# A change to a kernel

A Trainium2 kernel in raw Bass. Each change is traced through the code before it is run; then its result is given, and at the end why.

## The kernel

This version passes the check below. Parts that the changes do not touch are left out, as marked.

~~~python
from contextlib import ExitStack
import concourse.bass as bass
from concourse import mybir
F32 = mybir.dt.float32
F32R = mybir.dt.float32r
BF16 = mybir.dt.bfloat16
I32 = mybir.dt.int32
U8 = mybir.dt.uint8
ALU = mybir.AluOpType
ACT = mybir.ActivationFunctionType
AX = mybir.AxisListType.X
P = 128
LOWEST = -3.4028234663852886e38
SIGN = -2147483648
def wait(e, sem, value):
    if not isinstance(value, int) or value > 0:
        e.wait_ge(sem, value)
def wait_apart(e, sem, value, passed):
    e.wait_ge(sem, value)
    if not isinstance(value, int):
        e.sem_inc(passed, 1)
def cond_block(nc, x, s_in, cond, w_emb, b_emb, g_norm, w_qkv, g_q, g_k, w_out, out, ctx):
    B, N, D = x.shape
    T = N // P
    KT = D // P
    DH = g_q.shape[0]
    HEADS = D // DH
    PAIRS = HEADS // 2
    TOPK = 10240
    STEPS = 32
    WARM = 8
    WIDE = 256
    SHARE = 7 * (N // 2)
    EPS = 1e-6
    HALF = N // 2
    CHUNK = T * N // 4
    NC = B * KT
    assert T == 8 and KT == 8 and PAIRS == 8 and HALF == 512 and DH == 64
    def sem(name):
# ... lines 40 to 51 stand in the diff
    identr = sb("identr", [P, P], F32R)
    ident = identr[:].bitcast(F32)
    allp = sb("allp", [P, P])
    mz = sb("mz", [P, 2, DH + T], F32R)
    mx2 = sb("mx2", [P, 2, T, 2])
    paramsT = sb("paramsT", [P, NC + 24])
    gain = sb("gain", [P, 2 * KT, B])
    s_sb = sb("s_sb", [P, B, T])
    small = {n: sb(n, [P, w]) for n, w in dict(
# ... lines 61 to 72 left out
    inner = ExitStack()
    xh = inner.enter_context(nc.sbuf_tensor("xh", [P, KT, N], F32R))
    xl = inner.enter_context(nc.sbuf_tensor("xl", [P, 2, KT, P], F32R))
    heads_t = inner.enter_context(nc.sbuf_tensor("heads_t", [P, N], F32))
    ph = inner.enter_context(nc.sbuf_tensor("ph", [P, 3, N], F32R))
    pl = inner.enter_context(nc.sbuf_tensor("pl", [P, 3, N], F32R))
    wl = inner.enter_context(nc.sbuf_tensor("wl", [P, KT, 3, P], F32R))
    vh = inner.enter_context(nc.sbuf_tensor("vh", [P, 2, T, 2, DH + 1], F32R))
    vl = inner.enter_context(nc.sbuf_tensor("vl", [P, 2, T, 2, DH + 1], F32R))
    sB0 = inner.enter_context(nc.sbuf_tensor("sB0", [P, 4, N], F32R))
    sA0 = inner.enter_context(nc.sbuf_tensor("sA0", [P, 4, N], F32R))
    sB1 = inner.enter_context(nc.sbuf_tensor("sB1", [P, 4, N], F32R))
    sA1 = inner.enter_context(nc.sbuf_tensor("sA1", [P, 4, N], F32R))
    inner.close()
    sA, sB = [sA0, sA1], [sB0, sB1]
    inner = ExitStack()
    wemb_v = inner.enter_context(nc.sbuf_tensor("wemb", [P, KT, 2 * N], F32))
    inner.enter_context(nc.sbuf_tensor("below_wf", [P, N], F32))
    wf = inner.enter_context(nc.sbuf_tensor("wf", [P, KT, 3, P], F32))
# ... lines 92 to 97 stand in the diff
    x67 = inner.enter_context(nc.sbuf_tensor("x67", [P, 2, N], F32))
    inner.enter_context(nc.sbuf_tensor("below_xtmp", [P, N], F32))
    xtmp = inner.enter_context(nc.sbuf_tensor("xtmp", [P, 6, HALF], F32))
    pf = inner.enter_context(nc.sbuf_tensor("pf", [P, 3, N], F32))
    inner.close()
    inner = ExitStack()
    inner.enter_context(nc.sbuf_tensor("below_xlo", [P, KT * N + 3 * N], F32))
    xlo = inner.enter_context(nc.sbuf_tensor("xlo", [P, 6, HALF], F32R))
    inner.enter_context(nc.sbuf_tensor("below_xlo2", [P, 2 * N], F32))
    xlo2 = inner.enter_context(nc.sbuf_tensor("xlo2", [P, 2, HALF], F32R))
    inner.close()
# ... lines 109 to 122 left out
    def full_at(k):
        return xtmp[:, k, :] if k < 6 else pf[:, 2, (k - 6) * HALF:(k - 5) * HALF]
# ... lines 125 to 128 left out
    w_full, w_high, w_low = (a[:].rearrange("p k s c -> p (k s c)") for a in (wf, wh, wl))
    tb = otok[:].rearrange("p t c -> p (t c)")
    mask = xr[1][:].rearrange("p a n -> p (a n)").bitcast(BF16)
    ones = stage[:].rearrange("p a n -> p (a n)").bitcast(BF16)[:, 0:HALF]
# ... lines 133 to 138 left out
    cond_rows = pf[0:B, 0:2, :]
    xres, yout = pf[:, 0, :], pf[:, 1, :]
    pst = ctx.enter_context(nc.psum_tensor("pst", [P, 4, HALF], F32))
    ppv = ctx.enter_context(nc.psum_tensor("ppv", [P, 2, HALF], F32))
    pax = ctx.enter_context(nc.psum_tensor("pax", [P, 2, HALF], F32))
    paxr = pax[:].bitcast(F32R)
    d_par, d_wemb, d_gqk, d_s, d_tb, d_w, d_wo = (
        sem(n) for n in ("d_par", "d_wemb", "d_gqk", "d_s", "d_tb", "d_w", "d_wo"))
    d_key = [sem(f"d_key{t}") for t in range(T)]
    d_xin = [sem(f"d_xin{t}") for t in range(2)]
    d_x67 = [sem(f"d_x67{t}") for t in range(2)]
    d_x1 = [sem(f"d_x1{t}") for t in range(2)]
    d_res = [sem(f"d_res{t}") for t in range(2)]
    d_y = [sem(f"d_y{t}") for t in range(2)]
    c_pool, c_cst, c_par, c_parT, c_cnd, c_rows, c_cndT = (
        sem(n) for n in ("c_pool", "c_cst", "c_par", "c_parT", "c_cnd", "c_rows", "c_cndT"))
    k_max, k_key, k_exp, k_diag = sem("k_max"), sem("k_key"), sem("k_exp"), sem("k_diag")
    passed = sem("passed")
    y_mask, y_act, y_sum, y_up = sem("y_mask"), sem("y_act"), sem("y_sum"), sem("y_up")
    z_init, z_cnt, z_sum, z_tot, z_up = (sem(n) for n in ("z_init", "z_cnt", "z_sum", "z_tot", "z_up"))
    f_dve, f_tri, f_x1, f_sq, f_rs, f_xr, f_xt, f_ev = (
        sem(n) for n in ("f_dve", "f_tri", "f_x1", "f_sq", "f_rs", "f_xr", "f_xt", "f_ev"))
    a_qkv, a_sq, a_v, a_ss, a_rs, a_hi, a_lo, a_tr, a_ev, a_row, a_zero, a_g, a_qk = (
        sem(n) for n in ("a_qkv", "a_sq", "a_v", "a_ss", "a_rs", "a_hi", "a_lo", "a_tr", "a_ev", "a_row",
                         "a_zero", "a_g", "a_qk"))
    m_s, m_mx, m_cb, m_row, m_ev = (sem(n) for n in ("m_s", "m_mx", "m_cb", "m_row", "m_ev"))
    t_st, t_eh, t_ex, t_lo, t_pv, t_mv, t_tk, t_rl, t_on, t_ot, t_oe = (
        sem(n) for n in ("t_st", "t_eh", "t_ex", "t_lo", "t_pv", "t_mv", "t_tk", "t_rl", "t_on", "t_ot", "t_oe"))
    o_wi, o_mm, o_add = sem("o_wi"), sem("o_mm"), sem("o_add")
    d_ost, d_oe = sem("d_ost"), sem("d_oe")
# ... lines 169 to 174 stand in the diff
    oT_scr = nc.dram_tensor("oT_scr", [D, N], F32, kind="Internal").ap()
# ... lines 176 to 181 stand in the diff
    out_v = out.rearrange("b (p t) n -> b p t n", t=T)
    wqkv_v = w_qkv.rearrange("(k p) (s i c) -> p k s i c", p=P, s=3, i=PAIRS)
    def qkv_bank(alone, t):
        return ppv[:, 0, :] if alone and t % 2 else pax[:, 0, :]
    def row_banks(hh, alone=False):
        return pax if alone else pst[:, 2:4, :] if hh else pst[:, 0:2, :]
    def evicted(hh):
        return heads_t if hh else ostg
    def max_banks(alone, j):
        return ppv if alone and (j + j // T) % 2 else pax
    early = xhf[:, 0:KT - 1, HALF:N]
    def late(b, t):
        at = heads_t[:] if t % 2 else vhf[:, b % 2].rearrange("p t h d -> p (t h d)")
        return at[:, 0:(KT - 1) * P].rearrange("p (k c) -> p k c", c=P)
    def heads_of(b, k, t):
        if k == KT - 1:
# ... lines 198 to 203 stand in the diff
        def setup(self):
            e = self.e
            e.dma_start(s_sb[:], s_in.rearrange("b (p t) a -> p b (t a)", t=T)).then_inc(d_s, 16)
            self.load_keys(0)
            e.dma_start(params[0:NC, :], cond.rearrange("b (k p) -> (b k) p", p=P)).then_inc(d_par, 16)
            e.dma_start(params[NC:NC + 16, :], b_emb.rearrange("(k p) -> k p", p=P)).then_inc(d_par, 16)
            e.dma_start(params[NC + 16:NC + 24, :], g_norm.rearrange("(k p) -> k p", p=P)).then_inc(d_par, 16)
            e.dma_start(gqk[:, 0, :], g_q.partition_broadcast(P)).then_inc(d_gqk, 16)
            e.dma_start(gqk[:, 1, :], g_k.partition_broadcast(P)).then_inc(d_gqk, 16)
            e.dma_start(wemb_v[:], w_emb.rearrange("(k p) n -> p k n", p=P)).then_inc(d_wemb, 16)
            self.full_w(0)
            e.dma_start(wo[0][:], w_out.rearrange("(k p) n -> p k n", p=P)).then_inc(d_wo, 16)
# ... lines 216 to 218 left out
            e.dma_start(wo_scr, wo[0][:]).then_inc(d_wos, 16)
# ... lines 220 to 225 left out
        def key_tile(self, b, t):
            self.e.dma_start(keys[:, t, :], x_v[b, :, t, :]).then_inc(d_key[t], 16)
        def cond_row(self, b):
            self.e.dma_start(tb[:], cond[b, :].partition_broadcast(P)).then_inc(d_tb, 16)
        def full_w(self, n):
            wait(self.e, d_wst, 32 * n)
            for s in range(3):
                self.e.dma_start(wf[:, :, s, :], wqkv_v[:, :, s, n, :]).then_inc(d_w, 16)
        def keep_w(self, n):
            e = self.e
            e.wait_ge(w_l, 3 * (n + 1))
            e.dma_start(w_scr[n, :, 0, :], w_high.bitcast(F32)).then_inc(d_wst, 16)
            e.dma_start(w_scr[n, :, 1, :], w_low.bitcast(F32)).then_inc(d_wst, 16)
        def load_w(self, i):
            e = self.e
            e.wait_ge(d_wst, 32 * PAIRS)
            e.dma_start(w_high.bitcast(F32), w_scr[i, :, 0, :]).then_inc(d_w2, 16)
            e.dma_start(w_low.bitcast(F32), w_scr[i, :, 1, :]).then_inc(d_w2, 16)
# ... lines 244 to 258 left out
        def keep_tile(self, b, t):
            e = self.e
            e.wait_ge(f_x1, T * b + t + 1)
# ... lines 262 to 267 left out
        def boundary(self, ob, fb, kb):
            e = self.e
            if ob is not None:
                e.wait_ge(t_pv, CST + T * 2 * PAIRS * (ob + 1))
# ... lines 272 to 281 left out
            for t in range(T):
# ... lines 283 to 289 left out
                if fb is not None and t == 0:
                    wait(e, c_cnd, int(ob is None))
# ... lines 292 to 297 left out
            if ob is not None:
                e.wait_ge(o_mm, 2 * T * ob + 10)
# ... lines 300 to 303 left out
            for q in range(10, 2 * T):
# ... lines 305 to 308 left out
                if ob is not None:
                    self.store_half(ob, q)
                    if q == 11:
                        e.wait_ge(o_mm, 2 * T * ob + 12)
# ... lines 313 to 319 left out
        def heads_tile(self, b, t):
            self.e.dma_start(late(b, t), oT_pairs[:, 0:KT - 1, t * P:(t + 1) * P]).then_inc(d_oin[t % 2], 16)
        def residual(self, b, t, c):
            self.e.dma_start(xres[:, c * HALF:(c + 1) * HALF],
                             out_v[b, :, t, c * HALF:(c + 1) * HALF]).then_inc(d_res[c], 16)
        def store_half(self, b, q):
            e, t, c = self.e, q // 2, q % 2
            e.wait_ge(o_add, 2 * T * b + q + 1)
            e.dma_start(out_v[b, :, t, c * HALF:(c + 1) * HALF],
                        yout[:, c * HALF:(c + 1) * HALF]).then_inc(d_y[c], 16)
            if t + 1 < T:
                self.residual(b, t + 1, c)
        def pair(self, b, i, par, search, prep, first):
# ... lines 333 to 343 left out
            if not first:
                for h in range(2):
                    e.wait_ge(t_oe, 2 * (gp - 1) + h + 1)
                    e.dma_start(oT_pairs[:, i - 1, h * HALF:(h + 1) * HALF],
                                ostg[:, h * HALF:(h + 1) * HALF]).then_inc(d_ost, 16)
            if prep:
                for t in range(3, T):
                    self.load_xl(gp + 1, t)
                wait_apart(e, a_qkv, T * (gp + 2), passed)
                if gp + 2 < PAIRS:
# ... lines 354 to 367 stand in the diff
                self.e.wait_ge(d_x1[c], 16 * T // 2 * B)
    class Pool:
        def __init__(self, e):
            self.e = e
        def setup(self):
            e = self.e
            e.memset(spare[:, P:2 * P], 0.0).then_inc(c_pool, 1)
            e.memset(tri(0), 1.0).then_inc(c_pool, 1)
            e.memset(half4[:], -0.5).then_inc(c_pool, 1)
# ... lines 377 to 384 left out
            e.memset(vh[:].bitcast(F32).rearrange("p a t h d -> p (a t h) d")[:, :, DH:DH + 1], 1.0).then_inc(c_one, 1)
            e.memset(vl[:].bitcast(F32).rearrange("p a t h d -> p (a t h) d")[:, :, DH:DH + 1], 0.0).then_inc(c_one, 1)
            e.sem_inc(t_lo, CST)
# ... lines 388 to 394 left out
            e.wait_ge(d_wo, 16)
            for k in range(KT):
                cols = slice(k * P, (k + 1) * P)
                w = e.tensor_tensor(wo[0][:, k, cols], wo[0][:, k, cols], ident, ALU.add)
            w.then_inc(o_wi, 1)
        def split_w(self, n, c):
            e, cols = self.e, slice(c * N, (c + 1) * N)
            e.wait_ge(w_h, 3 * n + c + 1)
            e.tensor_tensor(w_low[:, cols], w_full[:, cols], w_high[:, cols].bitcast(F32),
                            ALU.subtract).then_inc(w_l, 1)
        def low(self, gp, hh, kt):
            e, w = self.e, T * (2 * gp + hh) + kt
            e.wait_ge(t_ex, CST + w + 1)
            e.tensor_tensor(pl[:, w % 3, :], pf[:, w % 3, :], ph[:, w % 3, :].bitcast(F32),
                            ALU.subtract).then_inc(t_lo, 1)
        def keys_tile(self, b, t):
            e, k = self.e, T * b + t
            wait_apart(e, k_key, 3 * k + 3, passed)
            e.affine_select(out=keys[:, t, :], in_=keys[:, t, :], compare_op=ALU.not_equal, fill=LOWEST,
# ... lines 414 to 423 left out
        def feature_low(self, b, g, k):
            e, cols = self.e, slice(g * HALF, (g + 1) * HALF)
            e.wait_ge(f_ev, 2 * KT * b + KT * g + k + 1)
            e.tensor_tensor(low_at(k), full_at(k), xh[:, k, cols].bitcast(F32), ALU.subtract).then_inc(f_lo, 1)
        def boundary(self, ob, fb, kb):
# ... lines 429 to 432 left out
            if ob is not None:
                e.wait_ge(t_pv, CST + T * 2 * PAIRS * fb)
# ... lines 435 to 474 left out
        def prep_tile(self, gp, t, par, alone=True):
            self.prep_scale(gp, t)
            self.prep_parts(gp, t, par, alone)
        def prep_scale(self, gp, t):
            e, u = self.e, T * gp + t
            cols = slice(4 * (t % 2), 4 * (t % 2) + 4)
            qk = qkn[:, t % 2, 0:4]
            wait_apart(e, a_ss, u + 1, passed)
            e.tensor_tensor(rs[:, cols], ss[:, cols], half4[:], ALU.pow).then_inc(a_rs, 1)
            wait_apart(e, a_qk, u + 1, passed)
            e.wait_ge(a_rs, 3 * u + 1)
            e.tensor_tensor(qk, qk, rs[:, cols].unsqueeze(2).broadcast_to([P, 4, DH]), ALU.mult).then_inc(a_rs, 1)
# ... lines 487 to 489 left out
        def prep_parts(self, gp, t, par, alone=True):
            e, u = self.e, T * gp + t
            st, qk, v = stage, qkn[:, t % 2, 0:4], qkn[:, t % 2, 4:6]
            wait(e, a_tr, u)
# ... lines 494 to 497 left out
            e.tensor_tensor(st[:, 0:2, DH:P], qk[:, 0:2, :], st[:, 0:2, 0:DH].bitcast(F32), ALU.subtract)
            e.tensor_tensor(st[:, 2:4, 0:DH], qk[:, 2:4, :], st[:, 2:4, DH:P].bitcast(F32),
                            ALU.subtract).then_inc(a_lo, 1)
            if alone:
                e.wait_ge(a_v, u + 1)
                e.tensor_tensor(vl[:, par, t, :, 0:DH], v, vh[:, par, t, :, 0:DH].bitcast(F32),
                                ALU.subtract).then_inc(a_vs, 1)
        def pair(self, b, i, par, search, prep, first):
# ... lines 506 to 509 left out
            e.wait_ge(t_lo, CST + 2 * T * gp)
            if first:
                if b > 0:
                    e.wait_ge(o_mm, 2 * T * b)
                    ones_col = vh[:].bitcast(F32).rearrange("p a t h d -> p a (t h) d")[:, 1 - par, :, DH:DH + 1]
# ... lines 515 to 519 left out
            if prep:
                e.wait_ge(t_pv, CST + 2 * T * gp)
# ... lines 522 to 525 left out
            self.low(gp, 0, 0)
            if prep:
                self.prep_tile(gp + 1, 0, 1 - par, False)
            self.low(gp, 0, 1)
            self.low(gp, 0, 2)
            if prep:
                self.prep_tile(gp + 1, 1, 1 - par, False)
            for t in range(2, T):
                if prep:
                    self.prep_tile(gp + 1, t, 1 - par, False)
                self.low(gp, (t + 1) // T, (t + 1) % T)
            for t in range(T + 1, 2 * T):
# ... lines 538 to 543 stand in the diff
        def __init__(self, e):
            self.e = e
        def setup(self):
            e = self.e
            for t in range(T):
                self.keys_tile(0, t)
            e.wait_ge(c_pool, 3)
            e.activation(carry[:], half4[:, 0:1], ACT.Copy).then_inc(t_ex, CST)
            e.wait_ge(c_par, 1)
            e.activation(paramsT[:], pax[:, 0, 0:NC + 24], ACT.Copy).then_inc(c_parT, 1)
            for c in range(3):
                self.split_w(0, c)
        def split_w(self, n, c):
            e, cols = self.e, slice(c * N, (c + 1) * N)
            e.wait_ge(d_w, 48 * (n + 1))
            e.activation(w_high[:, cols], w_full[:, cols], ACT.Copy).then_inc(w_h, 1)
        def keys_tile(self, b, t):
            e, k = self.e, T * b + t
            e.wait_ge(k_max, 2 * k + 2)
            e.activation(keys[:, t, :], keys[:, t, :], ACT.Exp, bias=knm[:, t:t + 1],
                         accum_out=kz[:, t:t + 1]).then_inc(k_exp, 1)
        def search_alone(self, b):
            e = self.e
            kv = keys[:].rearrange("p t n -> p (t n)")
# ... lines 568 to 572 left out
            e.activation(cond_rows[:, 0, :], pst[0:B, 2:4, :].rearrange("b a n -> b (a n)"), ACT.Copy)
            e.activation(cond_rows[:, 1, :], ppv[0:B, :, :].rearrange("b a n -> b (a n)"), ACT.Copy).then_inc(c_rows, 1)
        def feature_squares(self, b, t):
            e = self.e
            e.wait_ge(f_x1, T * b + t + 1)
            e.activation(tb, x_at(b, t), ACT.Square, accum_out=ssx[:, t:t + 1]).then_inc(f_sq, 1)
        def feature_rows(self, b, t):
# ... lines 580 to 583 left out
            e.activation(xr[side(b)][:, t % 4, :], x_at(b, t), ACT.Copy,
                         scale=rsx[:, t:t + 1]).then_inc(f_xr, 1)
        def feature_columns(self, b, g, k):
            e = self.e
            e.wait_ge(f_xt, 2 * KT * b + KT * g + k + 1)
            e.activation(xh[:, k, g * HALF:(g + 1) * HALF], ppv[:, k % 2, :], ACT.Identity,
                         scale=gain[:, k, bass.ds(b, 1)], bias=gain[:, KT + k, bass.ds(b, 1)])
            if g:
                e.wait_ge(a_qkv, T * PAIRS * b + 4)
# ... lines 593 to 604 stand in the diff
                self.feature_squares(fb, t)
                self.feature_rows(fb, t)
            if ob is None:
                e.wait_ge(c_cndT, 2)
            for k in range(KT):
                self.feature_columns(fb, 0, k)
                if k == 3:
                    self.feature_squares(fb, 4)
            self.feature_rows(fb, 4)
# ... lines 614 to 623 left out
            if ob is not None:
                e.wait_ge(o_mm, 2 * T * ob + 8)
# ... lines 626 to 629 left out
            if ob is None:
                e.wait_ge(d_wos, 16)
# ... lines 632 to 649 left out
        def rows_below(self, gp, par):
            e, some = self.e, allp[DH:DH + 1, None, :].broadcast_to([1, 2 * T, P])
            for hh, row, done in ((2, -1.0, a_row), (0, 0.0, a_zero)):
                e.activation(sA[par][DH:DH + 1, hh:hh + 2, :].rearrange("p a (t n) -> p (a t) n", t=T), some, ACT.Copy,
                             scale=0.0, bias=row).then_inc(done, 1)
        def search_tot(self, z, bank=0):
            e = self.e
            e.wait_ge(z_sum, z + 1)
            wait(e, z_up, 3 * z)
            e.activation(tot4[:], pax[:, bank, 6 * DH:6 * DH + 4], ACT.Copy, accum_out=tot[:]).then_inc(z_tot, 1)
        def prep_tile(self, gp, par, t, alone=False, z=None):
# ... lines 661 to 665 left out
            wait(e, a_ss, u)
# ... lines 667 to 669 left out
            if not alone:
                e.activation(vh[:, par, t, :, 0:DH], vp, ACT.Copy)
            wait(e, a_lo, u - 1)
            if alone:
                wait(e, a_vs, T * (gp // PAIRS) + t - 1)
                e.activation(qp, bank[:, 0:6 * DH], ACT.Copy).then_inc(a_qk, 1)
                e.activation(vh[:, par, t, :, 0:DH], vp, ACT.Copy).then_inc(a_v, 1)
            else:
                e.activation(qp[:, 0:4 * DH], bank[:, 0:4 * DH], ACT.Copy).then_inc(a_qk, 1)
        def stack_tile(self, gp, par, t):
            e, u = self.e, T * gp + t
            e.wait_ge(a_tr, u + 1)
            src = pax[:, 1, :].rearrange("p (h c) -> p h c", h=4)
            cols = slice(t * P, (t + 1) * P)
            e.activation(sB[par][:, :, cols], src, ACT.Copy)
            e.activation(sA[par][0:DH, 2:4, cols], src[DH:P, 2:4, :], ACT.Copy)
            e.activation(sA[par][0:DH, 0:2, cols], src[0:DH, 0:2, :], ACT.Copy).then_inc(a_ev, 1)
        def max_row(self, gp, par, hh, alone=False):
            e = self.e
            e.wait_ge(m_row, 2 * gp + hh + 1)
            e.activation(sA[par][DH:DH + 1, hh, :],
                         row_banks(hh, alone)[DH:DH + 1, :, :].rearrange("p a b -> p (a b)"), ACT.Copy).then_inc(m_ev, 1)
        def exp(self, gp, hh, kt, b=None):
            e, w = self.e, T * (2 * gp + hh) + kt
            e.wait_ge(t_st, w + 1)
            e.wait_ge(t_pv, CST + w - 2)
            src = pst[:, 2 * (kt % 2):2 * (kt % 2) + 2, :].rearrange("p a b -> p (a b)")
            e.activation(ph[:, w % 3, :], src, ACT.Exp, scale=DH ** -0.5).then_inc(t_eh, 1)
            if b and w % 3 == 0:
                e.wait_ge(o_add, 2 * T * b)
            if b and w % 3 == 1:
                for c in range(2):
                    e.wait_ge(d_y[c], 16 * T * b)
            e.activation(pf[:, w % 3, :], src, ACT.Exp, scale=DH ** -0.5).then_inc(t_ex, 1)
        def out_move(self, gp, hh, stored):
            e, g = self.e, 2 * gp + hh
            e.wait_ge(t_pv, CST + T * (g + 1))
            if hh == 0:
# ... lines 708 to 716 stand in the diff
            z = STEPS * b + 4 * i
            before = [step_before(b, i, t) if search else None for t in range(T)]
            new = b if first else None
            if first:
                e.wait_ge(d_xst, 256 * (b + 1))
            self.exp(gp, 0, 0, new)
            if before[0] is not None:
                self.search_tot(before[0], 1)
            self.max_row(gp, par, 1, not prep)
# ... lines 726 to 728 left out
            if not first and prep:
                self.out_rows(gp - 1, 0)
            self.exp(gp, 0, 2, new)
            if not first:
                self.out_rows(gp - 1, int(prep))
# ... lines 734 to 736 left out
            if not prep:
                self.out_rows(gp - 1, 1)
# ... lines 739 to 751 left out
                self.stack_tile(gp + 1, 1 - par, T - 2)
            self.out_move(gp, 0, (PAIRS - 1) * b + i)
            if search and not prep:
                self.search_tot(z + 1)
            self.exp(gp, 1, 1)
            if prep:
                self.stack_tile(gp + 1, 1 - par, T - 1)
            for t in range(T, 2 * T - 2):
# ... lines 760 to 765 stand in the diff
                self.max_row(gp + 1, 1 - par, 0)
            self.out_move(gp, 1, None)
            if search and not prep:
                self.search_tot(z + 3)
        def finish(self):
            pass
    class Vector:
        def __init__(self, e):
            self.e = e
        def setup(self):
            e = self.e
            e.memset(mz[:].bitcast(F32), 0.0).then_inc(c_cst, 1)
            e.memset(cnt[:], 0.0).then_inc(z_cnt, CST)
            e.memset(kz[:], 0.0).then_inc(t_on, CST)
# ... lines 780 to 784 left out
        def conditioning(self):
# ... lines 786 to 788 left out
            bias = paramsT[:, NC:NC + 16].unsqueeze(2).broadcast_to([P, 16, B])
            e.tensor_tensor(gain[:], pax[:, 1, 0:16 * B].rearrange("p (k b) -> p k b", b=B), bias,
                            ALU.add).then_inc(c_cndT, 1)
            e.wait_ge(c_cndT, 1)
            g = paramsT[:, NC + 16:NC + 24].unsqueeze(2).broadcast_to([P, KT, B])
            e.scalar_tensor_tensor(gain[:, 0:KT, :], gain[:, 0:KT, :], 1.0, g, ALU.add, ALU.mult).then_inc(c_cndT, 1)
        def keys_first(self, b, t):
            e, k, c = self.e, T * b + t, slice(t, t + 1)
            e.wait_ge(d_key[t], 16 * (b + 1))
            e.tensor_reduce(kmx[:, c], keys[:, t, :], axis=AX, op=ALU.max).then_inc(k_max, 1)
            e.wait_ge(k_max, 2 * k + 1)
            e.tensor_scalar(knm[:, c], kmx[:, c], -1.0, None, ALU.mult).then_inc(k_max, 1)
        def keys_last(self, b, t):
            e, k, c = self.e, T * b + t, slice(t, t + 1)
# ... lines 803 to 810 left out
            e.scalar_tensor_tensor(keys[:, t, :], tb[:], kw[:, c], keys[:, t, :], ALU.mult, ALU.mult).then_inc(k_key, 1)
# ... lines 812 to 820 left out
        def search_count(self, z, c):
            e = self.e
            kv = keys[:].rearrange("p t n -> p (t n)")[:, c * CHUNK:(c + 1) * CHUNK]
            e.wait_ge(z_cnt, CST + 4 * z + c)
# ... lines 825 to 836 left out
        def search_alone(self, b):
            e = self.e
            self.search_init(b, True)
            kv = keys[:].rearrange("p t n -> p (t n)")
            for z in range(STEPS):
# ... lines 842 to 854 left out
                wait(e, y_act, z)
                e.tensor_copy(state[:], ahead[:, 0, :])
                e.wait_ge(y_sum, z + 1)
                e.tensor_reduce(tot[:], pst[:, 0, 0:WIDE], axis=AX, op=ALU.add).then_inc(y_up, 1)
# ... lines 859 to 868 left out
        def search_last(self, kv):
# ... lines 870 to 891 left out
            e.tensor_reduce(tot[:], pst[:, 0, 0:WIDE], axis=AX, op=ALU.add).then_inc(y_up, 1)
# ... lines 893 to 899 left out
        def ties(self, b, c):
            e, n = self.e, F_STEPS * b
            kv = keys[:].rearrange("p t n -> p (t n)")
# ... lines 903 to 906 left out
        def ranks(self, b):
# ... lines 908 to 912 left out
            ties = neq
            if b == 0:
                e.copy_predicated(carry[:], acc[:], neq[:]).then_inc(y_up, 1)
                e.wait_ge(y_up, 7 * STEPS + 12)
                ties = carry
            e.scalar_tensor_tensor(r0[:], pre[:], ties[:], reach[:], ALU.subtract, ALU.add).then_inc(f_dve, 1)
            e.wait_ge(f_dve, n + 7)
            e.tensor_scalar(rank[:], r0[:], -1.0, float(TOPK), ALU.mult, ALU.add).then_inc(f_dve, 1)
            e.wait_ge(f_dve, n + 8)
# ... lines 922 to 930 stand in the diff
            if ob is not None:
                self.normalise(PAIRS * ob + PAIRS - 1, 1)
            for c in range(1, 4):
                self.ties(fb, c)
            self.ranks(fb)
            for t in range(T):
                if t == T - 1 and ob is not None:
                    self.prep_sums(gp, 0)
                self.finalise_tile(fb, t)
# ... lines 940 to 961 left out
            for t in range(4, T):
                self.prep_sums(gp, t)
                if kb is not None:
                    for k in ([2], [3, 4], [5, 6], [7])[t - 4]:
                        self.keys_last(kb, k)
                if t == 6:
                    self.add_half(ob, 12)
            self.add_half(ob, 13)
            for j in range(2 * T):
# ... lines 971 to 976 stand in the diff
                e.tensor_copy(carry[:], scn[r][:, N - 1:N]).then_inc(f_dve, 1)
            else:
                e.memset(carry[:], 0.0).then_inc(f_dve, 1)
            wait(e, f_x1, T * b + t)
            e.tensor_scalar(eqm[r][:], keys[:, t, :], thr_f, None, ALU.is_equal).then_inc(f_dve, 1)
            e.wait_ge(f_dve, n + 2)
            e.tensor_tensor_scan(scn[r][:], eqm[r][:], eqm[r][:], carry[:], ALU.add, ALU.max).then_inc(f_dve, 1)
            e.wait_ge(f_dve, n + 3)
            e.scalar_tensor_tensor(eqm[r][:], scn[r][:], rank[:], eqm[r][:], ALU.is_le, ALU.mult).then_inc(f_dve, 1)
# ... lines 986 to 989 left out
            e.scalar_tensor_tensor(x_at(b, t), keys[:, t, :], thr_f, x_at(b, t),
# ... lines 991 to 993 left out
            e.tensor_tensor(x_at(b, t), x_at(b, t), eqm[r][:], ALU.add).then_inc(f_x1, 1)
        def add_half(self, b, q):
# ... lines 996 to 998 left out
            e.wait_ge(o_mm, 2 * T * b + q + 1)
            e.wait_ge(d_res[c], 16 * (T * b + t + 1))
            wait(e, d_y[c], 16 * (T * b + t))
            cols = slice(c * HALF, (c + 1) * HALF)
            e.tensor_tensor(yout[:, cols], pst[:, q % 4, :], xres[:, cols], ALU.add).then_inc(o_add, 1)
        def prep_sums(self, gp, t):
# ... lines 1005 to 1008 left out
            wait(e, a_rs, 3 * u - 5)
            e.tensor_reduce(ss[:, 4 * (t % 2):4 * (t % 2) + 4], sq[:], axis=AX, op=ALU.add).then_inc(a_ss, 1)
        def value_low(self, gp, par, t):
            e, u = self.e, T * gp + t
            e.wait_ge(a_qk, u + 1)
            v = pax[:, 0, 4 * DH:6 * DH].rearrange("p (h d) -> p h d", h=2)
            e.tensor_tensor(vl[:, par, t, :, 0:DH], v, vh[:, par, t, :, 0:DH].bitcast(F32),
                            ALU.subtract).then_inc(a_v, 1)
        def row_max(self, gp, j, alone=False):
# ... lines 1018 to 1036 left out
        def pair(self, b, i, par, search, prep, first):
# ... lines 1038 to 1051 left out
                if prep:
                    self.value_low(gp + 1, 1 - par, t)
                if t > 0 and before[t] is not None:
                    self.search_update(before[t])
                if search:
                    self.search_count(z + t // 2, 2 * (t % 2))
                if search:
                    self.search_count(z + t // 2, 2 * (t % 2) + 1)
            if prep:
# ... lines 1061 to 1066 stand in the diff
        def finish(self):
            pass
    class Tensor:
        def __init__(self, e):
            self.e = e
        def setup(self):
            e = self.e
            e.wait_ge(d_par, 48)
            e.wait_ge(c_pool, 4)
            e.transpose(pax[:, 0, 0:NC + 24], params, ident[0:NC + 24, 0:NC + 24]).then_inc(c_par, 1)
            e.wait_ge(c_parT, 1)
            e.wait_ge(c_cst, 1)
            e.matmul(ppv[:, 1, 0:P], ident, ident, start=True, stop=True).then_inc(t_pv, CST)
        def search_alone(self, b):
# ... lines 1081 to 1083 left out
            for z in range(STEPS + 1):
                alone, cuts = z in (0, STEPS), cuts_of(z)[1:]
                for j in range(cuts[-1] // WIDE):
                    c = sum(j * WIDE >= cut for cut in cuts)
                    e.wait_ge(y_mask, masks_before(z) + c + 1)
                    i = e.matmul(pst[:, 0, 0:WIDE], ones[:, 0:P], mask[:, j * WIDE:(j + 1) * WIDE], start=(j == 0),
                                 stop=(alone and j == cuts[-1] // WIDE - 1), skip_group_check=True)
                if not alone:
                    e.wait_ge(y_act, z)
                    i = e.matmul(pst[:, 0, 0:1], allp[:], cnt[:, 0:1], start=False, stop=True, skip_group_check=True)
# ... lines 1094 to 1098 left out
                else:
                    for _ in range(WARM):
                        e.matmul(pst[:, 1, :], ones[:, 0:P], ones, start=True, stop=True)
            e.wait_ge(c_rows, 1)
            rows = cond_rows.rearrange("b a n -> b (a n)")
            for j in range(2 * KT):
                i = e.transpose(pax[:, 1, j * B:(j + 1) * B], rows[:, j * P:(j + 1) * P], ident[0:B, 0:B])
            i.then_inc(c_cnd, 1)
        def conditioning(self, k, half):
            e = self.e
            ct = paramsT[:, 0:NC].rearrange("p (b k) -> p k b", k=KT)
            for c in range(2 * half, 2 * half + 2):
                to = pst[0:B, 2 + c, :] if c < 2 else ppv[0:B, c - 2, :]
                i = e.matmul(to, ct[:, k, 0:B], wemb_v[:, k, c * HALF:(c + 1) * HALF],
# ... lines 1113 to 1115 left out
        def last_head(self, ob, fb):
            e, gp = self.e, PAIRS * ob + PAIRS - 1
            e.wait_ge(d_wo, 16 * (ob + 2))
            e.wait_ge(d_oe, 16 * (ob + 1))
# ... lines 1120 to 1127 left out
            self.out_rows(gp, 0)
            self.project(ob, 2, 0, 4)
            self.out_rows(gp, 1)
# ... lines 1131 to 1133 left out
            e.wait_ge(t_oe, 2 * PAIRS * (ob + 1))
# ... lines 1135 to 1185 left out
        def before(self, b):
            e = self.e
            e.wait_ge(f_dve, F_STEPS * b + 4)
            wait(e, c_tri, 2 * b)
# ... lines 1190 to 1202 left out
                i.then_inc(f_xt, 1)
                self.project(ob, q, k, k + 1)
        def project(self, b, q, lo=0, hi=KT):
            if b is None:
                return
            e, t, c = self.e, q // 2, q % 2
            if lo == 0:
                if t >= 4 and c == 0:
                    e.wait_ge(d_oin[t % 2], 16 * (2 * b + t // 2 - 1))
# ... lines 1212 to 1221 stand in the diff
                if t == 0 and gp < PAIRS:
                    e.wait_ge(w_h, 3 * (gp + 1))
                elif t == 0:
                    e.wait_ge(d_w2, 32 * (gp - PAIRS + 1))
                elif t > 1 or not alone:
                    e.wait_ge(a_v, u - 1 if alone else u)
                if alone and t == 0:
                    e.wait_ge(f_ev, 2 * KT * b + KT)
                elif alone and t == 4:
                    e.wait_ge(f_ev, 2 * KT * (b + 1))
            for n in range(lo, hi):
# ... lines 1233 to 1239 left out
                low = low_at(k)[:, (t % 4) * P:(t % 4 + 1) * P] if alone else xl[:, t % 2, k, :]
                a, w = ((xh[:, k, t * P:(t + 1) * P], wh), (xh[:, k, t * P:(t + 1) * P], wl), (low, wh))[m]
                i = e.matmul(qkv_bank(alone, t)[:, 0:6 * DH], a, w[:, k, :, :].rearrange("p s c -> p (s c)"),
                             start=(n == 0), stop=(n == 3 * KT - 1), skip_group_check=True)
# ... lines 1244 to 1247 left out
        def search_sum(self, z, bank=0):
            e = self.e
            e.wait_ge(z_cnt, CST + 4 * z + 4)
            e.matmul(pax[:, bank, 6 * DH:6 * DH + 4], allp[:], cnt[:, 0:4], start=True, stop=True).then_inc(z_sum, 1)
# ... lines 1252 to 1259 left out
        def score_max(self, gp, par, j, alone=False, halves=(0, 1)):
# ... lines 1261 to 1269 left out
            for c in halves:
# ... lines 1271 to 1274 left out
                e.matmul(max_banks(alone, j)[:, c, :], sA[par][0:DH + 1, hh, qt * P:(qt + 1) * P],
                         sA[par][0:DH + 1, 2 + hh, c * HALF:(c + 1) * HALF], start=True, stop=True).then_inc(m_s, 1)
        def max_row(self, gp, hh, alone=False):
# ... lines 1278 to 1283 left out
        def scores(self, gp, par, hh, kt, between=lambda: None):
# ... lines 1285 to 1287 left out
            e.wait_ge(t_ex, CST + w - 1)
            for m, (op, k) in enumerate(((sA[par], DH + 1), (sB[par], P))):
                for c in range(2):
                    i = e.matmul(pst[:, 2 * (kt % 2) + c, :], op[0:k, 2 + hh, kt * P:(kt + 1) * P],
                                 op[0:k, hh, c * HALF:(c + 1) * HALF], start=(m == 0), stop=(m == 1),
                                 skip_group_check=True)
# ... lines 1294 to 1296 left out
        def values(self, gp, par, hh, kt, between=lambda: None, begun=lambda: None):
            e, w = self.e, T * (2 * gp + hh) + kt
            if kt == 0:
# ... lines 1300 to 1306 left out
                else:
                    e.wait_ge(t_on, CST + 2 * gp)
            e.wait_ge(t_eh, w + 1)
            for m, v in enumerate((vh, vl)):
                for c in range(2):
                    e.matmul(ppv[0:DH + 1, c, :], v[:, par, kt, hh, :], ph[:, w % 3, c * HALF:(c + 1) * HALF],
                             start=(kt == 0 and m == 0), stop=False, skip_group_check=True)
# ... lines 1314 to 1316 left out
            e.wait_ge(t_lo, CST + w + 1)
            for c in range(2):
                i = e.matmul(ppv[0:DH + 1, c, :], vh[:, par, kt, hh, :], pl[:, w % 3, c * HALF:(c + 1) * HALF],
                             start=False, stop=(kt == T - 1), skip_group_check=True)
            i.then_inc(t_pv, 1)
        def out_tokens(self, gp, hh):
            e, g = self.e, 2 * gp + hh
            e.wait_ge(t_mv, 2 * gp + 2)
            e.wait_ge(t_on, CST + g)
# ... lines 1326 to 1330 left out
        def out_rows(self, gp, h):
            e = self.e
            if h == 0:
                e.wait_ge(t_on, CST + 2 * gp + 2)
            else:
                e.wait_ge(t_oe, 2 * gp + 1)
            for t in range(4):
                i = e.transpose(pax[:, 1, t * P:(t + 1) * P], otok[:, 4 * h + t, :], ident)
            i.then_inc(t_ot, 1)
        def pair(self, b, i, par, search, prep, first):
# ... lines 1341 to 1362 left out
            e.wait_ge(t_ex, CST + 2 * T * gp)
# ... lines 1364 to 1368 left out
            if prep:
# ... lines 1370 to 1374 left out
                if not first:
                    self.out_rows(gp - 1, 0)
            for t in range(2 * T):
                late = half_max if t > T else lambda: None
                if t + 2 < 2 * T and not (prep and t == 1):
                    self.scores(gp, par, (t + 2) // T, (t + 2) % T, late)
                    late()
                if prep and t == 0:
                    self.prep_tile(gp + 1, 1, hi=12)
                    if not first:
                        self.out_rows(gp - 1, 1)
                    self.prep_tile(gp + 1, 1, lo=12)
                    self.scores(gp, par, 0, 3)
                self.values(gp, par, t // T, t % T, late, late)
                late()
                if t < 2 and not prep:
                    e.wait_ge(m_ev, 2 * gp + 2)
                    self.out_rows(gp - 1, t)
                if prep and t == 0:
                    self.prep_tile(gp + 1, 2, hi=8)
                    if not first:
                        e.wait_ge(t_oe, 2 * gp)
# ... lines 1397 to 1405 left out
                if prep and t == 2 * T - 2:
                    e.wait_ge(t_ex, CST + T * (2 * gp + 2) - 1)
# ... lines 1408 to 1418 left out
    f_x1m = sem("f_x1m")
# ... lines 1420 to 1423 left out
    def program(s):
        s.setup()
        s.search_alone(0)
        s.boundary(None, 0, 1 if B > 1 else None)
        for b in range(B):
            batch(s, b, b < B - 1, b + 1 if b < B - 1 else None, b + 2 if b < B - 2 else None)
# ... lines 1430 to 1448 left out
def kernel(**inputs):
# ... lines 1450 to 1454 left out
    for name in NAMES:
        a = np.ascontiguousarray(inputs[name])
        arrays[f"in_{name}"] = a
        args.append(nc.dram_tensor(f"in_{name}", a.shape, mybir.dt.from_np(a.dtype), kind="ExternalInput").ap())
    args.append(nc.dram_tensor("out_x", arrays["in_x"].shape, F32, kind="ExternalOutput").ap())
    with ExitStack() as ctx:
# ... lines 1461 to 1463 left out
~~~

## The check

Each version is built for the chip and then run in the instruction-level simulator with its race detector on. The run must end, and the outputs must be finite and agree with the reference within bounds. A version can fail by a data race, a semaphore race, a deadlock, NaN or inf, wrong values, a read of memory that it has not written, or a refusal by the build. The simulator fills memory that was never written with NaN and refuses most reads of bytes that still belong to an earlier tile. The race detector takes semaphore waits and drains, with what follows from them, as order. Queue order serves between TensorE's matmuls and transposes, except in the row-tile case below; on another engine it does not order a compute instruction's write after an earlier compute instruction's read, whatever the distance. It also counts as data races, when nothing orders them, two engines on one PSUM bank and 32-partition quadrant, reads included; two matmuls from different row tiles of one tiling mode into one bank and quadrant; and two Pool instructions in which different Q7 cores both read or both write the same 16 partitions, the cores being counted from each operand's start partition. A wait on an engine's compute instruction covers its earlier compute instructions. Most reads of SBUF or PSUM bytes last written under another tensor's name are refused, padding included.

## Change 1, to the kernel above

~~~diff
--- before.py
+++ after.py
@@ -40,12 +40,19 @@
         return ctx.enter_context(nc.semaphore(name))
     def sb(name, shape, dt=F32):
         return ctx.enter_context(nc.sbuf_tensor(name, shape, dt))
+    inner = ExitStack()
+    wo_low = inner.enter_context(nc.sbuf_tensor("wo_low", [P, KT, N], F32R))
+    inner.close()
     keys = sb("keys", [P, T, N])
     wh = sb("wh", [P, KT, 3, P], F32R)
     stage = sb("stage", [P, 4, P], F32R)
     sq = sb("sq", [P, 4, DH + 1])
     qkn = sb("qkn", [P, 2, 6, DH])
     otok = sb("otok", [P, T, P])
+    inner = ExitStack()
+    last_low = inner.enter_context(nc.sbuf_tensor("last_low", [P, N], F32R))
+    piece_high = inner.enter_context(nc.sbuf_tensor("piece_high", [P, HALF], F32R))
+    inner.close()
     ostg = sb("ostg", [P, N])
     trash = sb("trash", [P, CHUNK], U8)
     gain_qk = sb("gain_qk", [P, DH])
@@ -92,6 +99,12 @@
     vhf = inner.enter_context(nc.sbuf_tensor("vhf", [P, 2, T, 2, DH + 1], F32))
     inner.enter_context(nc.sbuf_tensor("below_wo", [P, 2 * T * 2 * (DH + 1)], F32))
     wo = [inner.enter_context(nc.sbuf_tensor(f"wo{r}", [P, KT, N], F32)) for r in range(2)]
+    inner.close()
+    inner = ExitStack()
+    inner.enter_context(nc.sbuf_tensor("below_heads", [P, KT * N + 2 * KT * P], F32))
+    heads_r = inner.enter_context(nc.sbuf_tensor("heads_r", [P, N], F32R))
+    inner.enter_context(nc.sbuf_tensor("below_wo_high", [P, 14 * N + 3 * KT * P + 4 * T * 2 * (DH + 1)], F32))
+    wo_high = inner.enter_context(nc.sbuf_tensor("wo_high", [P, KT, N], F32R))
     inner.close()
     inner = ExitStack()
     xhf = inner.enter_context(nc.sbuf_tensor("xhf", [P, KT, N], F32))
@@ -169,6 +182,8 @@
     d_oin = [sem(f"d_oin{t}") for t in range(2)]
     w_h, w_l, f_lo, c_one, a_vs = (sem(n) for n in ("w_h", "w_l", "f_lo", "c_one", "a_vs"))
     c_eps = sem("c_eps")
+    d_wk, d_wh, p_h, p_l = sem("d_wk"), sem("d_wh"), sem("p_h"), sem("p_l")
+    h_h, h_l, h_l7 = sem("h_h"), sem("h_l"), sem("h_l7")
     d_wst, d_w2, d_wos, c_tri = sem("d_wst"), sem("d_w2"), sem("d_wos"), sem("c_tri")
     d_xst = sem("d_xst")
     d_xl = [sem(f"d_xl{r}") for r in range(2)]
@@ -176,6 +191,7 @@
     xl_scr = nc.dram_tensor("xl_scr", [T, P, KT * P], F32, kind="Internal").ap()
     xl_parts = xl_scr.rearrange("t p (k c) -> p t k c", k=KT)
     w_scr = nc.dram_tensor("w_scr", [PAIRS, P, 2, KT * 3 * P], F32, kind="Internal").ap()
+    wo_high_scr = nc.dram_tensor("wo_high_scr", [P, KT, N], F32, kind="Internal").ap()
     wo_scr = nc.dram_tensor("wo_scr", [P, KT, N], F32, kind="Internal").ap()
     oT_pairs = oT_scr.rearrange("(i p) n -> p i n", p=P)
     x_v = x.rearrange("b (p t) n -> b p t n", t=T)
@@ -198,6 +214,20 @@
             return ostg[:, t * P:(t + 1) * P]
         return early[:, k, t * P:(t + 1) * P] if t < 4 else late(b, t)[:, k, :]
     CST = 2
+    PIECES = 2 * KT
+    heads_high, last_high = xh[:, 0:KT - 1, 0:HALF], xh[:, KT - 1, :]
+    def piece(n):
+        return keys[:, n // 2, n % 2 * HALF:(n % 2 + 1) * HALF]
+    def piece_beside(b, i, slot):
+        n = 3 * (i - 1) + slot
+        return n if b == B - 1 and i > 0 and n < PIECES else None
+    def heads_full(t):
+        return early[:, :, t * P:(t + 1) * P] if t < 4 else late(B - 1, t)
+    def heads_left(t):
+        if t < 4:
+            return xh[:, 0:KT - 1, HALF + t * P:HALF + (t + 1) * P]
+        at = heads_r[:] if t % 2 else vh[:, (B - 1) % 2].rearrange("p t h d -> p (t h d)")
+        return at[:, 0:(KT - 1) * P].rearrange("p (k c) -> p k c", c=P)
     class Sync:
         def __init__(self, e):
             self.e = e
@@ -354,14 +384,32 @@
                     self.full_w(gp + 2)
                 elif gp + 2 < PAIRS * B:
                     self.load_w((i + 2) % PAIRS)
+                if b == B - 1:
+                    self.pieces(b, i)
             else:
                 e.wait_ge(t_pv, CST + 2 * T * gp)
                 e.wait_ge(d_wos, 16)
-                e.dma_start(wo[b % 2][:], wo_scr).then_inc(d_wo, 16)
+                if b == B - 1:
+                    e.wait_ge(d_wh, 16 * PIECES)
+                    e.dma_start(wo_high[:].bitcast(F32), wo_high_scr).then_inc(d_wo, 16)
+                else:
+                    e.dma_start(wo[b % 2][:], wo_scr).then_inc(d_wo, 16)
                 e.wait_ge(a_qkv, T * PAIRS * (b + 1))
                 e.wait_ge(d_ost, 32 * (PAIRS - 1) * (b + 1) + 16)
                 e.dma_start(early, oT_pairs[:, 0:KT - 1, 0:HALF]).then_inc(d_oe, 16)
                 self.heads_tile(b, 4)
+        def pieces(self, b, i):
+            e = self.e
+            if i == 0:
+                e.wait_ge(f_x1, T * B)
+                e.wait_ge(d_wos, 16)
+                e.dma_start(keys[:], wo_scr).then_inc(d_wk, 16)
+            for slot in range(3):
+                n = piece_beside(b, i, slot)
+                if n is not None:
+                    e.wait_ge(p_h, n + 1)
+                    e.dma_start(wo_high_scr[:, n // 2, n % 2 * HALF:(n % 2 + 1) * HALF],
+                                piece_high[:].bitcast(F32)).then_inc(d_wh, 16)
         def finish(self):
             for c in range(2):
                 self.e.wait_ge(d_y[c], 16 * T * B)
@@ -538,6 +586,15 @@
                 self.low(gp, 1, t - T)
                 if prep and gp + 2 < PAIRS and t in (10, 12, 15):
                     self.split_w(gp + 2, (t - 10) // 2)
+                if prep and t in (9, 11, 13):
+                    self.piece_low(piece_beside(b, i, (t - 9) // 2))
+        def piece_low(self, n):
+            e = self.e
+            if n is None:
+                return
+            e.wait_ge(p_h, n + 1)
+            e.tensor_tensor(wo_low[:, n // 2, n % 2 * HALF:(n % 2 + 1) * HALF], piece(n), piece_high[:].bitcast(F32),
+                            ALU.subtract).then_inc(p_l, 1)
         def finish(self):
             pass
     class Scalar:
@@ -593,12 +650,30 @@
                 e.wait_ge(d_xst, 128 * (2 * b + 1))
             e.activation(full_at(k), ppv[:, k % 2, :], ACT.Identity,
                          scale=gain[:, k, bass.ds(b, 1)], bias=gain[:, KT + k, bass.ds(b, 1)]).then_inc(f_ev, 1)
+        def piece_high(self, n):
+            e = self.e
+            if n is None:
+                return
+            e.wait_ge(d_wk, 16)
+            wait(e, p_l, n)
+            wait(e, d_wh, 16 * n)
+            e.activation(piece_high[:], piece(n), ACT.Copy).then_inc(p_h, 1)
+        def heads_round(self, b, t):
+            e = self.e
+            if t < 4:
+                e.wait_ge(d_oe, 16 * (b + 1))
+            else:
+                e.wait_ge(d_oin[t % 2], 16 * (2 * b + t // 2 - 1))
+                e.wait_ge(o_mm, 2 * T * b + 2 * (t - 3))
+            e.activation(heads_high[:, :, (t % 4) * P:(t % 4 + 1) * P], heads_full(t), ACT.Copy).then_inc(h_h, 1)
         def boundary(self, ob, fb, kb):
             e = self.e
             if ob is not None:
                 for h in range(2):
-                    self.out_rows(PAIRS * ob + PAIRS - 1, h)
+                    self.out_rows(PAIRS * ob + PAIRS - 1, h, fb is None)
             if fb is None:
+                for t in range(4, T):
+                    self.heads_round(ob, t)
                 return
             gp, par = PAIRS * fb, fb % 2
             for t in range(4):
@@ -708,9 +783,11 @@
                 e.wait_ge(d_ost, 32 * stored + 16)
             e.activation(evicted(hh)[0:DH + 1, :], ppv[0:DH + 1, :, :].rearrange("p a b -> p (a b)"),
                          ACT.Copy).then_inc(t_mv, 1)
-        def out_rows(self, gp, h):
+        def out_rows(self, gp, h, rounded=False):
             e = self.e
             e.wait_ge(t_ot, 2 * gp + h + 1)
+            if rounded:
+                e.activation(last_high[:, h * HALF:(h + 1) * HALF], pax[:, 1, :], ACT.Copy)
             e.activation(ostg[:, h * HALF:(h + 1) * HALF], pax[:, 1, :], ACT.Copy).then_inc(t_oe, 1)
         def pair(self, b, i, par, search, prep, first):
             e, gp = self.e, PAIRS * b + i
@@ -760,6 +837,10 @@
                 self.exp(gp, 1, t + 2 - T)
                 if prep and gp + 2 < PAIRS and t in (8, 10, 12):
                     self.split_w(gp + 2, (t - 8) // 2)
+                if prep and t in (8, 10, 12):
+                    self.piece_high(piece_beside(b, i, (t - 8) // 2))
+                if not prep and b == B - 1 and t in (9, 10, 11, 12):
+                    self.heads_round(b, t - 9)
                 if search and not prep and t == 11:
                     self.search_tot(z + 2)
             if prep:
@@ -922,9 +1003,19 @@
         def boundary(self, ob, fb, kb):
             e = self.e
             if fb is None:
+                self.heads_low(1)
                 self.normalise(PAIRS * ob + PAIRS - 1, 1)
+                for h in range(2):
+                    cols = slice(h * HALF, (h + 1) * HALF)
+                    e.wait_ge(t_oe, 2 * PAIRS * (ob + 1) - 1 + h)
+                    e.tensor_tensor(last_low[:, cols], ostg[:, cols], last_high[:, cols].bitcast(F32),
+                                    ALU.subtract).then_inc(h_l7, 1)
+                for t in range(2, 4):
+                    self.heads_low(t)
                 for q in range(2 * T):
                     self.add_half(ob, q)
+                    if q in (1, 3, 9, 11):
+                        self.heads_low({1: 4, 3: 5, 9: 6, 11: 7}[q])
                 return
             gp = PAIRS * fb
             self.ties(fb, 0)
@@ -971,6 +1062,11 @@
                 self.row_max(gp, j, True)
                 if j in (6, 13):
                     self.add_half(ob, 14 + (j > 6))
+        def heads_low(self, t):
+            e = self.e
+            e.wait_ge(h_h, t + 1)
+            e.tensor_tensor(heads_left(t), heads_full(t),
+                            heads_high[:, :, (t % 4) * P:(t % 4 + 1) * P].bitcast(F32), ALU.subtract).then_inc(h_l, 1)
         def finalise_tile(self, b, t):
             e, n, r = self.e, F_STEPS * b + 8 + 4 * t, side(b)
             if t > 0:
@@ -1061,6 +1157,10 @@
                 for j in range(2 * T):
                     self.row_max(gp + 1, j)
             else:
+                if b == B - 1:
+                    e = self.e
+                    e.wait_ge(t_lo, CST + 2 * T * (gp + 1))
+                    self.heads_low(0)
                 self.normalise(gp, 0)
                 if search:
                     self.search_update(z + 3)
@@ -1212,10 +1312,29 @@
                 if q >= 4:
                     e.wait_ge(o_add, 2 * T * b + q - 3)
             for k in range(lo, hi):
-                i = e.matmul(pst[:, q % 4, :], heads_of(b, k, t), wo[b % 2][:, k, c * HALF:(c + 1) * HALF],
-                             start=(k == 0), stop=(k == KT - 1), skip_group_check=True)
+                if b == B - 1:
+                    i = self.project_parts(b, q, k)
+                else:
+                    i = e.matmul(pst[:, q % 4, :], heads_of(b, k, t), wo[b % 2][:, k, c * HALF:(c + 1) * HALF],
+                                 start=(k == 0), stop=(k == KT - 1), skip_group_check=True)
             if hi == KT:
                 i.then_inc(o_mm, 1)
+        def project_parts(self, b, q, k):
+            e, t, c = self.e, q // 2, q % 2
+            if k == KT - 1:
+                e.wait_ge(h_l7, t // 4 + 1)
+                high, low = (a[:, t * P:(t + 1) * P] for a in (last_high, last_low))
+            else:
+                if k == 0:
+                    e.wait_ge(h_l, t + 1)
+                high, low = heads_high[:, k, (t % 4) * P:(t % 4 + 1) * P], heads_left(t)[:, k, :]
+            w_high, w_low = (a[:, k, c * HALF:(c + 1) * HALF] for a in (wo_high, wo_low))
+            for m, (a, w) in enumerate(((high, w_high), (high, w_low), (low, w_high))):
+                if k == 0 and m == 0 and t == 0 and c == 0:
+                    e.wait_ge(p_l, PIECES)
+                i = e.matmul(pst[:, q % 4, :], a, w, start=(k == 0 and m == 0), stop=(k == KT - 1 and m == 2),
+                             skip_group_check=True)
+            return i
         def prep_tile(self, gp, t, alone=False, z=None, lo=0, hi=3 * KT):
             e, u, b = self.e, T * gp + t, gp // PAIRS
             if lo == 0:
~~~

### Trace

1. The diff, hunk by hunk.
- `wo_low` takes the bytes of `keys`; `last_low` and `piece_high` take those of `ostg` and `trash`.
- `heads_r` and `wo_high` go into the big overlay.
- Semaphores `d_wk, d_wh, p_h, p_l, h_h, h_l, h_l7` and DRAM `wo_high_scr` are new.
- Helpers come for pieces, `heads_high`, `last_high`, `heads_left`.
- Sync: `pieces`, and a last-batch load of `wo_high`.
- Pool: `piece_low`. Scalar: `piece_high`, `heads_round`, and a second copy in `out_rows`.
- Vector: `heads_low`, and `last_low` in the final boundary. Tensor: `project_parts`, three f32r products per k.

2. Small overlays. `keys` is `[P, 8, 1024]` fp32, 32768 bytes, and `wo_low` is `[P, 8, 1024]` at the same start. `last_low` is 4096 bytes like `ostg`. `piece_high` is 2048 bytes, as is `trash` (CHUNK = 8*1024/4 = 2048, U8). Each lands exactly on its partner, so no space is added.

3. Big overlay, in floats. xh is 8192 and xl 2048, so `below_heads` = 10240 puts `heads_r` on `heads_t`. After it come ph 3N, pl 3N, wl 3*KT*P, vh and vl (together 4*T*2*65), sB0 4N and sA0 4N. That is 14N + 3*KT*P + 4*T*2*(DH+1), the text of `below_wo_high`. So `wo_high` covers sB1 and sA1, which is `wo1`.

4. Is sB1/sA1 free when `wo_high` is loaded? Boundaries start batch b at par b%2, and pairs alternate by `1 - par`, so pair 7 has par 1 - b%2. The old load used `wo[b % 2]`, and `late` uses `vhf[:, b % 2]`: both are the idle side. The fixed side 1 is idle if B is even. B comes from inputs that are not printed; the name does not settle it. For even B the kept wait `t_pv >= CST + 2*T*gp` protects the load as before.

5. Overwriting `keys`. Sync at i == 0 does `e.wait_ge(f_x1, T * B)`, reached after the last `finalise_tile` read of `keys`; no search or key tile follows in the last batch. `wo_scr` is complete by `d_wos`. The same f_x1 wait, through `d_wk`, puts Vector's last `trash` writes before the first `piece_high` write.

6. Piece trips: n = 3(i-1)+slot. Pair 1 gives 0, 1, 2; pair 3 gives 6, 7, 8; pair 6 gives only 15, as 16 and 17 fail `n < PIECES`. All sixteen occur while prep holds. For n = 7 Scalar waits p_l 7 and d_wh 112, so both readers of piece 6 have finished. Pool waits p_h 8 and subtracts in place: input under `keys`, output under `wo_low`. Each store DMA is gated by p_h, itself gated by the full previous d_wh, so increments never mix.

7. Can this ring lock? Scalar at t = 10 waits for slot 0's store. Sync issues it after `a_qkv >= T * (gp + 2)`. Scalar has already passed `stack_tile(..., T - 1)`, which needs the qkv product of tile 7, so that count is met. Pool reaches slot 0 after `low(gp, 1, 1)`, and exp(1,4) at t = 10 needs values only through kt 1. At t = 12 exp(1,6) needs kt 3, and Pool's low(1,3) precedes slot 1's `piece_low`. No cycle appears. Sync being held until t = 12 delays only next-pair loads as far as the printed lines show.

8. `class Scalar` defines a method `piece_high` and inside it writes `piece_high[:]`. Python methods do not look in class scope, so this resolves to the tensor. The local `w_high, w_low` of `project_parts` likewise leave the outer views alone.

9. Pair 7: Sync waits d_wh 256 before reading `wo_high_scr`, then a_qkv and d_ost, then loads `early`. Scalar's `heads_round` at t = 9..12 needs d_oe. The d_ost count needs both `out_rows(gp - 1, ...)`, which Scalar issued before t = 9, so the wait closes. The a_qkv wait also frees `xh[:, 0:7, 0:512]` and `xh[:, 7, :]` for `heads_high` and `last_high`.

10. Heads. `heads_low(t)` waits h_h t+1, reads the full values as `xhf`, `vhf` or `heads_t`, and writes the same bytes as `xh`, `vh` or `heads_r`. The matmul reads those latter names, so the rule on names holds. For t = 4, `heads_round` waits o_mm 2 past the batch base, so t = 0's two projections have left slot 0; for t = 7 it waits 8, so t = 3's q = 6, 7 have. d_oin at t = 4, 5 is 2b+1 loads and at t = 6, 7 is 2b+2, matching two loads per parity per batch. A DMA of tile 6 into `vhf` follows o_mm 10, after tile 4's matmuls and hence Vector's write.

11. Last head: `t_oe` value 2*PAIRS*(ob+1)-1 is 2*gp+1, half 0 evicted, and the next is half 1. `last_high` precedes `ostg` on Scalar, so the wait covers both. Vector then replaces `ostg` by `last_low` in place. Tensor waits h_l7 t//4+1 before k = 7: columns 0 to 511 need half 0, the rest half 1.

12. Boundary order: could Vector block Tensor? q = 0..3 need h_l 1 and 2, given before `normalise(..., 1)`. q = 4..7 need h_l 3 and 4, given before `add_half`. heads_low(4) follows add 1, and its rounding needs o_mm 2; (5) follows add 3 and needs o_mm 4; (6) follows add 9 and tile 6 is fetched after o_mm 10; (7) follows add 11 and o_mm 12. Only the issue of `heads_tile(ob, 5)` lies in omitted lines: Vector now needs it before add 4. Nothing printed places it behind later stores.

13. Operands. The three products are high·high, high·low and low·high, with start only at k 0, m 0 and stop at k 7, m 2. The Trainium skill limits a matmul to one bank of 512 fp32, and each output is one `pst` bank. It also says the flag clears a bank's bits over the written quadrants, and one group per bank is open. `p_l >= 16` at the first product covers all of `wo_low`; `d_wo` in `last_head` covers `wo_high`. Pool touches SBUF only.

14. No fault was found in the printed lines. The riskiest new access is the in-place overwrite of `keys` by `wo_low`, closed by `p_h`, `p_l` and `f_x1 >= T * B`. Left over are the parity of B and the place of tile 5's load. The forecast is a pass.

Verdict before the run: it passes the check (chance of passing: 77 in 100).

### Result

The version passed the check. It also gave the right result on a Trainium2 chip.

## Why change 1 passed

A near version failed with a data race:

~~~text
PsumBankConflict: PSUM bank conflict (core 0): PE WRITE(pax) and the earlier Activation READ(pax) both use PSUM bank 7, partitions 0-31, and nothing orders them: the earlier instruction is Activation instruction #3159 and engine PE is only synchronized with Activation instructions through #3158.
Prior Instruction I-12825 : ACT Activation out=[dt.float32r@xh_set+7168:[[8192, 128], [1, 512]]] in=[dt.float32@pax_set+512:[[1024, 128], [1, 512]], 0, 1, 0] func=ActivationFunctionType.Copy  update:S[h_h7]++1
[cut]
~~~

From that version to this one:

~~~diff
--- before.py
+++ after.py
@@ -184,5 +184,5 @@
     c_eps = sem("c_eps")
     d_wk, d_wh, p_h, p_l = sem("d_wk"), sem("d_wh"), sem("p_h"), sem("p_l")
-    h_h, h_l, h_h7, h_l7 = sem("h_h"), sem("h_l"), sem("h_h7"), sem("h_l7")
+    h_h, h_l, h_l7 = sem("h_h"), sem("h_l"), sem("h_l7")
     d_wst, d_w2, d_wos, c_tri = sem("d_wst"), sem("d_w2"), sem("d_wos"), sem("c_tri")
     d_xst = sem("d_xst")
@@ -671,7 +671,5 @@
             if ob is not None:
                 for h in range(2):
-                    self.out_rows(PAIRS * ob + PAIRS - 1, h)
-                    if fb is None:
-                        e.activation(last_high[:, h * HALF:(h + 1) * HALF], pax[:, 1, :], ACT.Copy).then_inc(h_h7, 1)
+                    self.out_rows(PAIRS * ob + PAIRS - 1, h, fb is None)
             if fb is None:
                 for t in range(4, T):
@@ -786,7 +784,9 @@
             e.activation(evicted(hh)[0:DH + 1, :], ppv[0:DH + 1, :, :].rearrange("p a b -> p (a b)"),
                          ACT.Copy).then_inc(t_mv, 1)
-        def out_rows(self, gp, h):
+        def out_rows(self, gp, h, rounded=False):
             e = self.e
             e.wait_ge(t_ot, 2 * gp + h + 1)
+            if rounded:
+                e.activation(last_high[:, h * HALF:(h + 1) * HALF], pax[:, 1, :], ACT.Copy)
             e.activation(ostg[:, h * HALF:(h + 1) * HALF], pax[:, 1, :], ACT.Copy).then_inc(t_oe, 1)
         def pair(self, b, i, par, search, prep, first):
@@ -1008,5 +1008,5 @@
                 for h in range(2):
                     cols = slice(h * HALF, (h + 1) * HALF)
-                    e.wait_ge(h_h7, h + 1)
+                    e.wait_ge(t_oe, 2 * PAIRS * (ob + 1) - 1 + h)
                     e.tensor_tensor(last_low[:, cols], ostg[:, cols], last_high[:, cols].bitcast(F32),
                                     ALU.subtract).then_inc(h_l7, 1)
@@ -1015,6 +1015,6 @@
                 for q in range(2 * T):
                     self.add_half(ob, q)
-                    if q % 2 and q < 8:
-                        self.heads_low(q // 2 + 4)
+                    if q in (1, 3, 9, 11):
+                        self.heads_low({1: 4, 3: 5, 9: 6, 11: 7}[q])
                 return
             gp = PAIRS * fb
~~~

The easiest place to break is PSUM bank `pax[:, 1, :]` at the last head. Scalar now reads it twice per half, for `last_high` and for `ostg`, and TensorE refills it for half 1 after only `e.wait_ge(t_oe, 2 * gp + 1)`. This version places the `last_high` copy before the `ostg` copy that carries `.then_inc(t_oe, 1)`. By the check's rule a wait on an engine's compute instruction covers its earlier compute instructions, so that one wait covers both reads.

The near version read the bank for `last_high` after the `t_oe` increment and signalled `h_h7`, which no printed TensorE line waits on. The message shows it: Activation #3159, a copy from `pax` that updates `h_h7`, is unordered with a PE write, because PE is synchronized only through #3158. Likely #3158 is the `ostg` copy and the write a transpose of the half-1 `out_rows`; the PE instruction is cut.

Vector's wait moves to `2 * PAIRS * (ob + 1) - 1 + h`, which is 2*gp+1+h, so it too follows both copies. The deciding rule, two engines on one bank and quadrant, is the check's; the Trainium skill's PSUM page agrees and calls it a hardware error. The near version on a chip: not run.

The trace in hindsight. The forecast was right. One phrase is false: step 12 says that only the issue of `heads_tile(ob, 5)` lies in omitted lines, but the issues of tiles 6 and 7 are not printed either; only the waits on `o_mm` 10 and 12 are. Step 11 decided most: "`last_high` precedes `ostg` on Scalar, so the wait covers both" is the ordering that the near version lacked. The trace applied it only to Vector's subtraction and never tested TensorE's half-1 transposes against the extra read of `pax[:, 1, :]`, and its closing step named the `keys` overwrite as the riskiest access instead. Step 10's fetch of tile 6 after `o_mm` 10, step 12's placing of tile 5's load and step 5's claim about `trash` rested on left-out lines. The pass shows no fault from these, nor from the parity of B left open in step 4, in the run that was made.

To carry over. When a second read of a PSUM bank is added beside an existing eviction on the same engine, check that it comes before the instruction whose increment lets TensorE rewrite the bank, or that TensorE waits for the new read too, not only that the new read's consumer waits.
